# A change to a kernel

A Trainium2 kernel in raw Bass for eight cores. Each change is traced through the code before it is run; then its result is given, and at the end why.

## The inputs

From the reference program:

~~~python
kernel_name = 'mk_adaln_ffn_d2_seqx_r4_e9cbd0'
~~~

The reference program's inputs, by name, type and shape, before any split over the cores:

~~~text
x: float32 [64, 64, 1024]
cond_128: float32 [64, 128]
fside_S_0: float32 [64]
L0_cond_W0: float32 [128, 128]
L0_cond_b0: float32 [128]
L0_cond_W1: float32 [128, 128]
L0_cond_b1: float32 [128]
L0_cond_W2: float32 [128, 8]
L0_cond_b2: float32 [8]
L0_cond_weight: float32 [8, 64, 64, 1]
L0_cond_bias_k: float32 [8, 64]
L0_ffn_A: float32 [64, 16, 1024]
L0_ffn_B: float32 [64, 1024, 16]
L0_ffn_Wr: float32 [64, 1024]
L1_cond_weight: float32 [64, 16, 9]
L1_cond_c_weight: float32 [64, 128]
L1_ffn_qw: int32 [1024, 1024]
L1_ffn_sw: float32 []
L1_ffn_bias: float32 [1024]
~~~

## The kernel

This version passes the check below. Parts that the changes do not touch are left out, as marked.

~~~python
import numpy as np
import concourse.bass as bass
from concourse import mybir
from contextlib import ExitStack
NCORES = 8
def adaln_ffn_core(nc, x, xa, mlp, rowvec, mixk, wr, a1, an, b, q, conv_taps, sw, bias, out):
    f32, f32r, bf16, i32 = mybir.dt.float32, mybir.dt.float32r, mybir.dt.bfloat16, mybir.dt.int32
    ALU, ACT, AX = mybir.AluOpType, mybir.ActivationFunctionType, mybir.AxisListType
    P = 128
    T, _, L = x.shape
    NG, CG = 4, 16
    C = NG * CG
    BT = P // C
    NB = BT * T
    NK = rowvec.shape[1] - C - P - T
    ROWS = T * P
    E = HID = P
    LC = L // P
    KX = wr.shape[1] // LC
    JC = an.shape[0]
    R = JC * P // KX
    D = NO = L
    HALF = 512
    KH = JC // 2
    SCALING = 32.0 / R
    LOWEST = -3.4028234663852886e38
    PH = P // CG
    M = L // PH
    PAD = 4
    NQ = 2
    OG = C // NG
    assert M == P and PH * OG == P and BT == 2 and NB * C == ROWS == HALF and D == 2 * HALF and JC * P == 2 * HALF
    EMB, W0, B0, W1, B1, W2 = 0, NB, NB + HID, NB + HID + 1, NB + 2 * HID + 1, NB + 2 * HID + 2
    B2, FSIDE, SEL, OF = 0, NK, NK + C, NK + C + P
    WK = 0
    CW = WK + C * NK
    OWN = CW + C
    DIAG = OWN + BT
    BIAS_K = DIAG + NK
    BIAS_OWN = BIAS_K + P
    MIXK = BIAS_OWN + NK
    with ExitStack() as ctx:
        base = -(-nc.sbuf_base // 64) * 64
        SIZE = {f32: 4, f32r: 4, i32: 4, bf16: 2}
        free = [base]
        def sb(name, shape, dt=f32, at=free):
            size = SIZE[dt]
            for n in shape[1:]:
                size *= n
            here = at[0]
            at[0] += -(-size // 32) * 32
            return nc.alloc_sbuf_tensor_at(name, shape, dt, offset=here)
        xb_at = [free[0]]
        xb = sb("xb", [P, T, L])
        xb_end = free[0]
        NRAW = 4
# ... lines 57 to 79 left out
        NLATE = 3
        early_at = [b_hi_end - NLATE * D * 4]
        early2_at = [b_lo_end - NLATE * D * 2]
        slots3_at = [free[0]]
# ... lines 84 to 95 left out
        assert free[0] <= nc.sbuf_usable_end
        x_hi = sb("x_hi", [P, LC, ROWS], f32r, xt_at)
        x_lo = sb("x_lo", [P, LC, ROWS], f32r, xt_at)
        assert xt_at[0] <= xt_end
        slots_at, slots2_at = [b_hi_end - JC * D * 4], [b_lo_end - JC * D * 2]
        slots = (raw + [sb(f"slot{i}", [P, L], f32, slots_at) for i in range(JC - NLATE)]
                 + [sb(f"slot{i}", [P, L], f32, slots2_at) for i in range(JC - NLATE, JC - NLATE + 2)]
                 + [sb(f"slot{i}", [P, L], f32, slots3_at) for i in range(JC - NLATE + 2, JC - NLATE + 4)]
                 + [sb(f"slot{JC - NLATE + 4}", [P, L], f32, slots4_at)])
        assert slots3_at[0] <= taps_end and slots4_at[0] <= x1_ph_end
        assert slots_at[0] <= b_hi_end - NLATE * D * 4 and slots2_at[0] <= b_lo_end - NLATE * D * 2
        q_hi = sb("q_hi", [P, LC, NO], f32r, late_at)
        runs_hi = sb("runs_hi", [P, BT * NG, M + 1], f32r, late_at)
        runs_lo = sb("runs_lo", [P, BT * NG, M + 1], bf16, late_at)
        z = sb("z", [P, PH, P], f32, late_at)
        z_hi = [sb("z_hi0", [P, PH, P], f32r, late_at), sb("z_hi1", [P, PH, P], f32r, raw_at)]
        z_lo = [sb("z_lo0", [P, PH, P], f32r, late_at), sb("z_lo1", [P, PH, P], f32r, raw_at)]
        taps_raw = sb("taps_raw", [P, NQ, NG, P], f32, runs_at)
        assert late_at[0] <= late_end
        wr_parts = sb("wr_parts", [P, LC, 2 * KX], f32r, xb_at)
        wr_raw = sb("wr_raw", [P, LC, KX], f32, xb_at)
        bias_terms = sb("bias_terms", [P, T, P], f32, xb_at)
        sc_t = sb("sc_t", [P, ROWS], f32, xb_at)
        agg_w = sb("agg_w", [P, T, P], f32, xb_at)
        prod = sb("prod", [P, 2, C, NK], f32, xb_at)
        assert xb_at[0] <= xb_end
        bias_hi = sb("bias_hi", [P, T, P], f32r, stage_at)
        ones_r = sb("ones_r", [P, P], f32r, stage_at)
        assert stage_at[0] <= stage_end
        mlp_sb = sb("mlp_sb", [P, NB + 2 * HID + 2 + NK], f32, early_at)
        mixk_sb = sb("mixk_sb", [P, MIXK], f32, early_at)
        rowvec_sb = sb("rowvec_sb", [NB, NK + C + P + T], f32, early_at)
        h_mlp = sb("h_mlp", [HID, 2, NB], f32, early_at)
        ones = sb("ones", [P, P], f32, early_at)
        l_max = sb("l_max", [NB, 1], f32, early_at)
        l_sum = sb("l_sum", [NB, 1], f32, early_at)
        l_inv = sb("l_inv", [NB, 1], f32, early_at)
        l_exp = sb("l_exp", [NB, NK], f32, early_at)
        l_of = sb("l_of", [NB, T, NK], f32, early_at)
        att = sb("att", [P, T, NK], f32, early_at)
        att_diag = sb("att_diag", [P, T, NK], f32, early_at)
        att_own = sb("att_own", [P, T], f32, early_at)
        agg_sum = sb("agg_sum", [P, 2, C], f32, early_at)
        rsw = sb("rsw", [P, KX], f32, early_at)
        warm = sb("warm", [P, 1], f32, early_at)
        assert early_at[0] <= b_hi_end
        s_pre = sb("s_pre", [P, T, KX], f32, early2_at)
        s_all = sb("s_all", [P, T, KX], f32, early2_at)
        best = sb("best", [P, T, 2, 8], f32, early2_at)
        b_own_terms = sb("b_own_terms", [P, T, NK], f32, early2_at)
        b_own = sb("b_own", [P, T], f32, early2_at)
        rsw_all = sb("rsw_all", [P, KX], f32, early2_at)
        e_sum = sb("e_sum", [P, T], f32, early2_at)
        e_inv = sb("e_inv", [P, T], f32, early2_at)
        gates = sb("gates", [P, T, P // KX, KX], f32, early2_at)
        ctx_own = sb("ctx_own", [NB, C], f32, early2_at)
        filler = sb("filler", [P, HALF], bf16, early2_at)
        assert early2_at[0] <= b_lo_end
        s_cut = prod[:, 0, :, :].rearrange("p c k -> p (c k)")[:, 0:T * KX].rearrange("p (t k) -> p t k", k=KX)
        s_rest = prod[:, 1, :, :].rearrange("p c k -> p (c k)")[:, 0:T * KX].rearrange("p (t k) -> p t k", k=KX)
        s_exp = prod[:, 0, :, :].rearrange("p c k -> p (c k)")[:, T * KX:2 * T * KX].rearrange("p (t k) -> p t k", k=KX)
        ctx_rows = nc.dram_tensor("ctx_rows", [NB, C], f32, kind="Internal").ap()
        x1_phases = nc.dram_tensor("x1_phases", [T, PH, P, M], f32, kind="Internal").ap()
        ps = ctx.enter_context(nc.psum_tensor("ps", [P, 8, HALF], f32))
        P0 = (0, 1, 2, 3)
        SC_T, SMALL, AGG_B = 4, 5, 7
        MLP, LOGITS, ATT, CTX = 0, 2 * NB, 2 * NB + NK, 2 * NB + (1 + T) * NK
        P1 = (6, 7, 0, 4)
        SC, RSW, G_T = 0, T * KX, 1
        MIX = ((2, 3, 4, 5), (6, 7, 0, 1), (6, 7, 0, 1), (6, 7, 0, 1))
        X1 = ((2, 3), (4, 5), (2, 3), (0, 1))
        X1_USER = (None, None, 0, None)
        Z = (4, 6)
        Y = (0, 1)
        YCUT = [((0, HALF), (HALF, HALF))] * T
        def sem(name):
            return ctx.enter_context(nc.semaphore(name))
        mlp_in, rowvec_in, mixk_in = sem("mlp_in"), sem("rowvec_in"), sem("mixk_in")
        x_in = [sem(f"x_in{t}") for t in range(T)]
        wr_in, taps_in, bias_in = sem("wr_in"), sem("taps_in"), sem("bias_in")
        raw_in = [sem(f"raw_in{i}") for i in range(len(slots))]
        zeroed, consts, filler_sb = sem("zeroed"), sem("consts"), sem("filler_sb")
        hid_ps, hid_sb, logits_ps, att_ps = sem("hid_ps"), sem("hid_sb"), sem("logits_ps"), sem("att_ps")
        soft, soft_exp, l_of_sb, att_sb, att_own_sb = sem("soft"), sem("soft_exp"), sem("l_of_sb"), sem("att_sb"), sem("att_own_sb")
        x_hi_sb, x_lo_sb = sem("x_hi_sb"), sem("x_lo_sb")
        a0_first_sb = sem("a0_first_sb")
        a0_hi_sb, a1_hi_sb, a0_lo_sb, a1_lo_sb = sem("a0_hi_sb"), sem("a1_hi_sb"), sem("a0_lo_sb"), sem("a1_lo_sb")
        step_ps, p_ps, p_hi_sb, p_lo_sb = sem("step_ps"), sem("p_ps"), sem("p_hi_sb"), sem("p_lo_sb")
        mix_step, agg_w_sb, agg_hi_sb, agg_lo_sb = sem("mix_step"), sem("agg_w_sb"), sem("agg_hi_sb"), sem("agg_lo_sb")
        ones_r_sb, bias_hi_sb, bias_lo_sb = sem("ones_r_sb"), sem("bias_hi_sb"), sem("bias_lo_sb")
        bias_terms_sb, agg_b_ps, agg_b_sb = sem("bias_terms_sb"), sem("agg_b_ps"), sem("agg_b_sb")
        ctx_ps, ctx_sb, ctx_out, ctx_in = sem("ctx_ps"), sem("ctx_sb"), sem("ctx_out"), sem("ctx_in")
        b_own_step = sem("b_own_step")
        wr_hi_sb, wr_lo_sb, rsw_sb, rs_sb = sem("wr_hi_sb"), sem("wr_lo_sb"), sem("rsw_sb"), sem("rs_sb")
        sc_t_ps, sc_t_sb, s_pre_ps, s_pre_sb, sc_ps = (sem("sc_t_ps"), sem("sc_t_sb"), sem("s_pre_ps"), sem("s_pre_sb"),
                                                       sem("sc_ps"))
        gate_step, gate_exp, gates_sb, g_t_ps, g_t_sb = (sem("gate_step"), sem("gate_exp"), sem("gates_sb"),
                                                         sem("g_t_ps"), sem("g_t_sb"))
        b_hi_sb, b_lo_sb, q_sb = sem("b_hi_sb"), sem("b_lo_sb"), sem("q_sb")
        taps_hi_sb, taps_lo_sb = sem("taps_hi_sb"), sem("taps_lo_sb")
        h_ps, h_lead, h_sum, hg_sb = sem("h_ps"), sem("h_lead"), sem("h_sum"), sem("hg_sb")
        hg_hi_sb, hg_lo_sb = sem("hg_hi_sb"), sem("hg_lo_sb")
        x1_ps, x1_ph_sb, x1_sb, x1_bias = sem("x1_ps"), sem("x1_ph_sb"), sem("x1_sb"), sem("x1_bias")
        x1_phases_in = [sem(f"x1_phases_in{t}") for t in range(T)]
        runs_in = [sem(f"runs_in{t}") for t in range(T)]
        runs_zeroed, runs_hi_sb, runs_lo_sb = sem("runs_zeroed"), sem("runs_hi_sb"), sem("runs_lo_sb")
        conv_ps, z_step, z_sb, z_hi_sb, z_lo_sb = (sem("conv_ps"), sem("z_step"), sem("z_sb"), sem("z_hi_sb"),
                                                   sem("z_lo_sb"))
        y_ps, y_sb, y_out = sem("y_ps"), sem("y_sb"), sem("y_out")
        LOADS = [(("xa", 0), 4), (("xa", 1), 5), (("xa", 2), 6), (("xa", 3), 7), (("xa", 4), 8), (("xa", 5), 9),
                 (("xa", 6), 10), (("xa", 7), 0), (("a1", 0), 1), (("a1", 1), 2), (("a1", 2), 3), (("a1", 3), 4),
                 (("an", 0), 5), (("an", 1), 6), (("an", 2), 7), (("an", 3), 8),
                 (("an", 4), 0), (("an", 5), 1), (("an", 6), 2), (("an", 7), 3)]
        LOADS += [(("b", 0), 11), (("b", 1), 12), (("b", 2), 13), (("b", 3), 0), (("b", 4), 1), (("b", 5), 2),
                  (("b", 6), 3), (("b", 7), 11)]
        LOADS += [(("q", n), n % NRAW) for n in range(LC)]
        ORDER = [load for load, _ in LOADS]
        SLOT = dict(LOADS)
        SOURCE = {"xa": xa, "a1": a1, "an": an, "b": b, "q": q}
        def users(which, n):
            place = ORDER.index((which, n))
            return [load for load in ORDER[:place] if SLOT[load] == SLOT[which, n]]
        def raw_of(which, n):
            return slots[SLOT[which, n]]
        def raw_arrived(which, n):
            return raw_in[SLOT[which, n]], 16 * (len(users(which, n)) + 1)
        def upper(plane):
            return plane.bitcast(bf16).rearrange("p (n two) -> p n two", two=2)[:, :, 1]
        def a_lo_of(c):
            return a_lo[:, c, :]
        def a1_raw(c):
            return raw_of("a1", c // 2)[:, c % 2 * HALF:(c % 2 + 1) * HALF]
        def pair(t, half):
            at = MIX[t][2 * half]
            return ps[:, at:at + 2, :].rearrange("p k n -> p (k n)").rearrange("p (c u n) -> p c u n", u=2, n=P)
        block = ctx.enter_context(nc.Block())
        @block.sync
        def _(sp):
            def raw_free(which, n):
                if which == "xa":
                    sp.wait_ge(x_lo_sb, n + 1)
                    sp.wait_ge(a0_lo_sb, n + 1)
                elif which == "a1":
                    sp.wait_ge(a1_lo_sb, 2 * n + 2)
                elif which == "an":
                    sp.wait_ge(rs_sb, n + 1)
                elif which == "b":
                    sp.wait_ge(b_lo_sb, n + 1)
                else:
                    sp.wait_ge(q_sb, n + 1)
            def load(which, n):
                if users(which, n):
                    raw_free(*users(which, n)[-1])
                slot = SLOT[which, n]
                dst = slots[slot][:, :]
                sp.dma_start(dst.bitcast(i32) if which == "q" else dst, SOURCE[which][n, :, :]).then_inc(raw_in[slot], 16)
            sp.dma_start(mlp_sb[:, :], mlp).then_inc(mlp_in, 16)
            load("xa", 0)
            sp.dma_start(rowvec_sb[:, :], rowvec).then_inc(rowvec_in, 16)
            load("xa", 1)
            load("xa", 2)
            sp.dma_start(mixk_sb[:, :], mixk).then_inc(mixk_in, 16)
            load("xa", 3)
            load("xa", 4)
            sp.dma_start(wr_raw[:, :, :].rearrange("p c k -> p (c k)"), wr).then_inc(wr_in, 16)
            for c in range(5, LC):
                load("xa", c)
            for n in range(LC // 2):
                load("a1", n)
            for n in range(4):
                load("an", n)
            for n in range(3):
                load("b", n)
            sp.wait_ge(ctx_sb, 1)
            sp.dma_start(ctx_rows, ctx_own[:, :]).then_inc(ctx_out, 16)
            for n in range(4, JC):
                load("an", n)
            sp.wait_ge(ctx_out, 16)
            for n in range(3, 7):
                load("b", n)
            sp.wait_ge(sc_t_ps, 1)
            sp.dma_start(xb[:, 0, :], x[0, :, :]).then_inc(x_in[0], 16)
            sp.wait_ge(rsw_sb, 1)
            sp.wait_ge(agg_b_ps, 1)
            sp.dma_start(xb[:, 1, :], x[1, :, :]).then_inc(x_in[1], 16)
            sp.wait_ge(sc_ps, 1)
            sp.wait_ge(agg_lo_sb, T)
            sp.dma_start(xb[:, 2, :], x[2, :, :]).then_inc(x_in[2], 16)
            load("b", 7)
            sp.wait_ge(gates_sb, 1 + P // KX)
            sp.dma_start(xb[:, 3, :], x[3, :, :]).then_inc(x_in[3], 16)
            sp.dma_start(taps_raw[:, :, :, :].rearrange("p q g n -> p (q g n)"), conv_taps).then_inc(taps_in, 16)
            sp.dma_start(sw_bc[:, :], sw.broadcast_to([P, 1])).then_inc(bias_in, 16)
            sp.dma_start(bias_bc[:, :], bias.broadcast_to([P, NO])).then_inc(bias_in, 16)
            sp.dma_start(ctx_bc[:, :], ctx_rows.rearrange("(one b) o -> one (b o)", one=1)
                         .broadcast_to([P, NB * C])).then_inc(ctx_in, 16)
            for n in range(LC):
                load("q", n)
            def to_runs(t):
                sp.wait_ge(x1_ph_sb, 2 * (t + 1))
                sp.dma_start(x1_phases[t].rearrange("h r m -> r h m"), x1_ph[:, :, :]).then_inc(x1_phases_in[t], 16)
                if t == 0:
                    sp.wait_ge(runs_zeroed, 2)
                else:
                    sp.wait_ge(runs_lo_sb, BT * t)
                sp.wait_ge(x1_phases_in[t], 16)
                for lo, m0 in ((0, 1), (PAD, 0)):
                    sp.dma_start(runs[lo * CG:(lo + PAD) * CG, :, m0:m0 + M],
                                 x1_phases[t, PAD - lo:2 * PAD - lo, :, :].rearrange("h (c a) m -> (h c) a m", c=CG)).then_inc(runs_in[t], 16)
            def store(t):
                for h in range(2):
                    sp.wait_ge(y_sb, 2 * t + h + 1)
                    hs = slice(h * HALF, (h + 1) * HALF)
                    sp.dma_start(out[t, :, hs], xb[:, t, hs]).then_inc(y_out, 16)
            for t in range(T):
                to_runs(t)
            for t in range(T):
                store(t)
            sp.wait_ge(y_out, 16 * 2 * T)
        @block.gpsimd
        def _(pool):
            pool.memset(ident[:, :], 0.0).then_inc(zeroed, 1)
            pool.wait_ge(zeroed, 1)
            pool.affine_select(out=ident[:, :], in_=ident[:, :], compare_op=ALU.not_equal, fill=1.0,
                               base=0, pattern=[[-1, P]], channel_multiplier=1).then_inc(consts, 1)
            pool.memset(ones[:, :], 1.0).then_inc(consts, 1)
            def add_bias(t):
                pool.wait_ge(x1_sb, 2 * (t + 1))
                pool.tensor_tensor(xb[:, t, :], xb[:, t, :], bias_bc[:, :], ALU.add).then_inc(x1_bias, 1)
            pool.wait_ge(mixk_in, 16)
            pool.wait_ge(att_own_sb, 2)
            pool.tensor_tensor(bias_terms[:, :, :], mixk_sb[:, BIAS_K:BIAS_K + P].unsqueeze(1).broadcast_to([P, T, P]),
                               att_own[:, :].unsqueeze(2).broadcast_to([P, T, P]), ALU.mult).then_inc(bias_terms_sb, 1)
            pool.wait_ge(bias_in, 32)
            for t in range(T):
                add_bias(t)
        @block.scalar
        def _(act):
            act.wait_ge(consts, 1)
            act.activation(warm[:, :], ident[:, 0:1], ACT.Gelu)
            act.wait_ge(mlp_in, 16)
            for n, at in enumerate((B0, B1)):
                act.wait_ge(hid_ps, n + 1)
                act.activation(h_mlp[:, n, :], ps[:, SMALL, MLP + n * NB:MLP + (n + 1) * NB], ACT.Gelu,
                               bias=mlp_sb[:, at:at + 1]).then_inc(hid_sb, 1)
            def xa_lead(c):
                act.wait_ge(*raw_arrived("xa", c))
                act.activation(x_hi[:, c, :], raw_of("xa", c)[:, 0:ROWS], ACT.Copy).then_inc(x_hi_sb, 1)
                if c >= 1:
                    act.activation(a_hi[:, c, :], raw_of("xa", c)[:, ROWS:ROWS + HALF], ACT.Copy).then_inc(a0_hi_sb, 1)
            def a_lead(c):
                if c < LC - 1:
                    act.wait_ge(step_ps, c + 1)
                else:
                    act.wait_ge(p_ps, T)
                act.wait_ge(*raw_arrived("a1", c // 2))
                act.activation(a_hi[:, c, :], a1_raw(c), ACT.Copy).then_inc(a1_hi_sb, 1)
            def row_sum(n):
                act.wait_ge(*raw_arrived("an", n))
                act.activation(raw_of("an", n)[:, :], raw_of("an", n)[:, :], ACT.Copy,
                               accum_out=rs_t[:, n:n + 1]).then_inc(rs_sb, 1)
            def p_lead(half, t):
                act.wait_ge(p_ps, T * half + t + 1)
                act.activation(p_hi[:, t, half * HALF:(half + 1) * HALF], ps[:, (P0, P1)[half][t], :],
                               ACT.Copy).then_inc(p_hi_sb, 1)
            def agg_lead(t):
                act.wait_ge(agg_w_sb, t + 1)
                act.activation(agg_hl[:, t, 0, :], agg_w[:, t, :], ACT.Copy).then_inc(agg_hi_sb, 1)
            def b_lead(n):
                act.wait_ge(*raw_arrived("b", n))
                if n == 0:
                    act.wait_ge(a1_lo_sb, LC)
                elif n <= 4:
                    act.wait_ge(rs_sb, n)
                if n >= JC - NLATE:
                    act.wait_ge(sc_ps, 1)
                act.activation(b_hi[:, n, :], raw_of("b", n)[:, :], ACT.Copy).then_inc(b_hi_sb, 1)
            def q_float(n):
                act.wait_ge(*raw_arrived("q", n))
                act.activation(q_hi[:, n, :], raw_of("q", n)[:, :].bitcast(i32), ACT.Copy).then_inc(q_sb, 1)
            def hg_lead(t, half):
                act.wait_ge(hg_sb, 2 * t + half + 1)
                act.activation(hg_hi[:, half * KH:(half + 1) * KH, t * P:(t + 1) * P], stage[:, half, :, :],
                               ACT.Copy).then_inc(hg_hi_sb, 1)
            def runs_lead(t):
                act.wait_ge(runs_in[t], 32)
                if t >= 1:
                    act.wait_ge(conv_ps, BT * t)
                for bt in range(BT):
                    gs = slice(bt * NG, (bt + 1) * NG)
                    act.activation(runs_hi[:, gs, :], runs[:, gs, :], ACT.Copy).then_inc(runs_hi_sb, 1)
            def z_lead(t):
                act.wait_ge(z_sb, BT * (t + 1))
                if t >= 2:
                    act.wait_ge(y_ps, 2 * (t - 1))
                for h in range(2):
                    hs = slice(h * PH // 2, (h + 1) * PH // 2)
                    act.activation(z_hi[t % 2][:, hs, :], z[:, hs, :], ACT.Copy).then_inc(z_hi_sb, 1)
            xa_lead(0)
            xa_lead(1)
            act.activation(warm[:, :], ident[:, 0:1], ACT.Exp)
            xa_lead(2)
            xa_lead(3)
            act.wait_ge(soft, 3)
            act.activation(l_exp[:, :], l_exp[:, :], ACT.Exp, accum_out=l_sum[:, :]).then_inc(soft_exp, 1)
            xa_lead(4)
            act.wait_ge(wr_in, 16)
            act.activation(wr_parts[:, :, 0:KX], wr_raw[:, :, :], ACT.Copy).then_inc(wr_hi_sb, 1)
            xa_lead(5)
            xa_lead(6)
            xa_lead(7)
            act.wait_ge(consts, 2)
            act.activation(ones_r[:, :], ones[:, :], ACT.Copy).then_inc(ones_r_sb, 1)
            a_lead(0)
            a_lead(1)
            a_lead(2)
            act.wait_ge(bias_terms_sb, 1)
            act.activation(bias_hi[:, :, :], bias_terms[:, :, :], ACT.Copy).then_inc(bias_hi_sb, 1)
            agg_lead(0)
            a_lead(3)
            act.wait_ge(sc_t_ps, 1)
            act.activation(sc_t[:, :], ps[:, SC_T, :], ACT.Copy).then_inc(sc_t_sb, 1)
            a_lead(4)
            row_sum(0)
            agg_lead(1)
            a_lead(5)
            row_sum(1)
            a_lead(6)
            agg_lead(2)
            a_lead(7)
            row_sum(2)
            p_lead(0, 0)
            p_lead(0, 1)
            agg_lead(3)
            p_lead(0, 2)
            p_lead(0, 3)
# ... lines 432 to 478 left out
        def _(dve):
            dve.memset(filler[:, :], 1.0).then_inc(filler_sb, 1)
            def xa_rest(c):
                dve.wait_ge(x_hi_sb, c + 1)
                dve.tensor_tensor(x_lo[:, c, :], raw_of("xa", c)[:, 0:ROWS], x_hi[:, c, :].bitcast(f32),
                                  ALU.subtract).then_inc(x_lo_sb, 1)
                if c == 0:
                    dve.wait_ge(a0_first_sb, 1)
                else:
                    dve.wait_ge(a0_hi_sb, c)
                dve.tensor_tensor(a_lo_of(c), raw_of("xa", c)[:, ROWS:ROWS + HALF], a_hi[:, c, :].bitcast(f32),
                                  ALU.subtract).then_inc(a0_lo_sb, 1)
            def a_rest(c):
                dve.wait_ge(a1_hi_sb, c + 1)
                dve.tensor_tensor(a_lo_of(c), a1_raw(c), a_hi[:, c, :].bitcast(f32), ALU.subtract).then_inc(a1_lo_sb, 1)
            def mix_terms(t):
                kernels = mixk_sb[:, WK:WK + C * NK].rearrange("p (o k) -> p o k", k=NK)
                dve.tensor_tensor(prod[:, t % 2, :, :], kernels, att[:, t, :].unsqueeze(1).broadcast_to([P, C, NK]),
                                  ALU.mult).then_inc(mix_step, 1)
            def mix_sum(t):
                dve.wait_ge(mix_step, 2 * t + 1)
                dve.tensor_reduce(agg_sum[:, t % 2, :], prod[:, t % 2, :, :], AX.X, ALU.add).then_inc(mix_step, 1)
                dve.wait_ge(mix_step, 2 * t + 2)
                dve.tensor_tensor(agg_w[:, t, :].rearrange("p (c b g) -> p c b g", b=BT, g=NG),
                                  agg_sum[:, t % 2, :].rearrange("p (c g) -> p c g", g=NG).unsqueeze(2).broadcast_to([P, CG, BT, NG]),
                                  mixk_sb[:, OWN:OWN + BT].unsqueeze(1).unsqueeze(3).broadcast_to([P, CG, BT, NG]),
                                  ALU.mult).then_inc(agg_w_sb, 1)
            def agg_rest(t):
                dve.wait_ge(agg_hi_sb, t + 1)
                dve.tensor_tensor(agg_hl[:, t, 1, :], agg_w[:, t, :], agg_hl[:, t, 0, :].bitcast(f32),
                                  ALU.subtract).then_inc(agg_lo_sb, 1)
            def p_rest(half, t):
                ks = slice(half * HALF, (half + 1) * HALF)
                dve.wait_ge(p_hi_sb, T * half + t + 1)
                dve.tensor_tensor(p_lo[:, t, ks], ps[:, (P0, P1)[half][t], :], p_hi[:, t, ks].bitcast(f32),
                                  ALU.subtract).then_inc(p_lo_sb, 1)
# ... lines 515 to 528 left out
            def gated(t):
                ts = slice(t * P, (t + 1) * P)
                for half in range(2):
                    dve.wait_ge(h_sum, 2 * t + half + 1)
                    dve.tensor_tensor(stage[:, half, :, :], stage[:, half, :, :],
                                      g_t[:, ts].unsqueeze(1).broadcast_to([P, KH, P]), ALU.mult).then_inc(hg_sb, 1)
            def hg_rest(t):
                for half in range(2):
                    cs, ts = slice(half * KH, (half + 1) * KH), slice(t * P, (t + 1) * P)
                    dve.wait_ge(hg_hi_sb, 2 * t + half + 1)
                    dve.tensor_tensor(hg_lo[:, cs, ts], stage[:, half, :, :], hg_hi[:, cs, ts].bitcast(f32),
                                      ALU.subtract).then_inc(hg_lo_sb, 1)
            def b_rest(n):
                dve.wait_ge(b_hi_sb, n + 1)
                if n == JC - NLATE:
                    dve.wait_ge(g_t_ps, 1)
                dve.tensor_tensor(b_lo[:, n, :], raw_of("b", n)[:, :], b_hi[:, n, :].bitcast(f32),
                                  ALU.subtract).then_inc(b_lo_sb, 1)
            def x1_half(t, h):
                xs = xb[:, t, h * HALF:(h + 1) * HALF]
                dve.wait_ge(x1_ps, 2 * t + h + 1)
                dve.wait_ge(x_in[t], 16)
                if t >= 1 and h == 0:
                    dve.wait_ge(x1_phases_in[t - 1], 16)
                dve.scalar_tensor_tensor(out=x1_ph[:, :, h * HALF // PH:(h + 1) * HALF // PH].rearrange("p h m -> p m h"),
                                         in0=ps[:, X1[t][h], :].rearrange("p (m h) -> p m h", h=PH), scalar=SCALING,
                                         in1=xs.rearrange("p (m h) -> p m h", h=PH),
                                         op0=ALU.mult, op1=ALU.add).then_inc(x1_ph_sb, 1)
                dve.scalar_tensor_tensor(out=xs, in0=ps[:, X1[t][h], :], scalar=SCALING, in1=xs,
                                         op0=ALU.mult, op1=ALU.add).then_inc(x1_sb, 1)
            def runs_rest(t):
                for bt in range(BT):
                    gs = slice(bt * NG, (bt + 1) * NG)
                    dve.wait_ge(runs_hi_sb, BT * t + bt + 1)
                    dve.tensor_tensor(runs_lo[:, gs, :], runs[:, gs, :], runs_hi[:, gs, :].bitcast(f32),
                                      ALU.subtract).then_inc(runs_lo_sb, 1)
            def z_sum(t):
                for bt in range(BT):
                    n = BT * t + bt
                    parts = ps[:, Z[bt]:Z[bt] + 2, :].rearrange("p k n -> p (k n)").rearrange(
                        "p (g q h o) -> p q g h o", g=NG, q=2, h=PH)
                    zs = z[:, :, :].rearrange("p h (o b g) -> p b g h o", b=BT, g=NG)[:, bt, :, :, :]
                    add = ctx_bc[:, n * C:(n + 1) * C].rearrange("p (g o) -> p g o", g=NG).unsqueeze(2).broadcast_to(
                        [P, NG, PH, OG])
                    dve.wait_ge(conv_ps, n + 1)
                    if t >= 1 and bt == 0:
                        dve.wait_ge(z_lo_sb, 2 * t)
                    dve.tensor_tensor(zs, parts[:, 0, :, :, :], add, ALU.add).then_inc(z_step, 1)
                    dve.wait_ge(z_step, n + 1)
                    dve.tensor_tensor(zs, parts[:, 1, :, :, :], zs, ALU.add).then_inc(z_sb, 1)
            def z_rest(t):
                for h in range(2):
                    hs = slice(h * PH // 2, (h + 1) * PH // 2)
                    dve.wait_ge(z_hi_sb, 2 * t + h + 1)
                    dve.tensor_tensor(z_lo[t % 2][:, hs, :], z[:, hs, :], z_hi[t % 2][:, hs, :].bitcast(f32),
                                      ALU.subtract).then_inc(z_lo_sb, 1)
            def result(t):
                dve.wait_ge(x1_bias, t + 1)
                for h in range(2):
                    xs = xb[:, t, h * HALF:(h + 1) * HALF]
                    dve.wait_ge(y_ps, 2 * t + h + 1)
                    dve.scalar_tensor_tensor(out=xs, in0=ps[:, Y[h], :], scalar=sw_bc[:, 0:1], in1=xs,
                                             op0=ALU.mult, op1=ALU.add).then_inc(y_sb, 1)
            dve.wait_ge(*raw_arrived("xa", 0))
            dve.tensor_copy(a_hi[:, 0, :], raw_of("xa", 0)[:, ROWS:ROWS + HALF]).then_inc(a0_first_sb, 1)
            xa_rest(0)
            dve.wait_ge(rowvec_in, 16)
            dve.wait_ge(logits_ps, 1)
            dve.tensor_tensor(l_exp[:, :], ps[0:NB, SMALL, LOGITS:LOGITS + NK], rowvec_sb[:, B2:B2 + NK], ALU.add).then_inc(soft, 1)
            dve.wait_ge(soft, 1)
            dve.tensor_reduce(l_max[:, :], l_exp[:, :], AX.X, ALU.max).then_inc(soft, 1)
            dve.wait_ge(soft, 2)
            dve.tensor_scalar(out=l_exp[:, :], in0=l_exp[:, :], scalar1=l_max[:, 0:1], scalar2=None,
                              op0=ALU.subtract).then_inc(soft, 1)
            xa_rest(1)
            xa_rest(2)
            xa_rest(3)
            dve.wait_ge(soft_exp, 1)
            dve.reciprocal(l_inv[:, :], l_sum[:, :]).then_inc(soft, 1)
            dve.wait_ge(soft, 4)
            dve.scalar_tensor_tensor(out=l_of[:, :, :], in0=l_exp[:, :].unsqueeze(1).broadcast_to([NB, T, NK]), scalar=l_inv[:, 0:1],
                                     in1=rowvec_sb[:, OF:OF + T].unsqueeze(2).broadcast_to([NB, T, NK]),
                                     op0=ALU.mult, op1=ALU.mult).then_inc(l_of_sb, 1)
            xa_rest(4)
            dve.wait_ge(wr_in, 16)
            dve.tensor_reduce(rsw[:, :], wr_raw[:, :, :].rearrange("p c k -> p k c"), AX.X, ALU.add).then_inc(rsw_sb, 1)
            dve.wait_ge(att_ps, 1)
            dve.tensor_copy(att[:, :, :], ps[:, SMALL, ATT:ATT + T * NK].rearrange("p (t k) -> p t k", k=NK)).then_inc(att_sb, 1)
            dve.wait_ge(mixk_in, 16)
            dve.wait_ge(att_sb, 1)
            dve.tensor_tensor(att_diag[:, :, :], att[:, :, :],
                              mixk_sb[:, DIAG:DIAG + NK].unsqueeze(1).broadcast_to([P, T, NK]), ALU.mult).then_inc(att_own_sb, 1)
            dve.tensor_tensor(b_own_terms[:, :, :], att[:, :, :],
                              mixk_sb[:, BIAS_OWN:BIAS_OWN + NK].unsqueeze(1).broadcast_to([P, T, NK]), ALU.mult).then_inc(b_own_step, 1)
            xa_rest(5)
            dve.wait_ge(att_own_sb, 1)
            dve.tensor_reduce(att_own[:, :], att_diag[:, :, :], AX.X, ALU.add).then_inc(att_own_sb, 1)
            dve.wait_ge(b_own_step, 1)
            dve.tensor_reduce(b_own[:, :], b_own_terms[:, :, :], AX.X, ALU.add).then_inc(b_own_step, 1)
            dve.wait_ge(wr_hi_sb, 1)
            dve.tensor_tensor(wr_parts[:, :, KX:2 * KX], wr_raw[:, :, :], wr_parts[:, :, 0:KX].bitcast(f32),
                              ALU.subtract).then_inc(wr_lo_sb, 1)
            dve.wait_ge(ctx_ps, 1)
            dve.tensor_tensor(ctx_own[:, :], ps[0:NB, SMALL, CTX:CTX + C], rowvec_sb[:, FSIDE:FSIDE + C], ALU.add).then_inc(ctx_sb, 1)
            xa_rest(6)
            mix_terms(0)
            xa_rest(7)
            mix_sum(0)
            mix_terms(1)
            a_rest(0)
            a_rest(1)
            agg_rest(0)
            mix_sum(1)
            mix_terms(2)
            a_rest(2)
            a_rest(3)
            agg_rest(1)
            mix_sum(2)
            mix_terms(3)
# ... lines 648 to 758 left out
        def _(pe):
            def keep_clock(n):
                for _ in range(n):
                    pe.matmul(ps[:, P1[0], :], filler[:, 0:P], filler[:, :], start=True, stop=True)
            def hidden_part(bank, c, t, part, first, final):
                w, v = (x_hi, x_lo, x_hi)[part], (a_hi[:, c, :], upper(a_hi[:, c, :]), a_lo_of(c))[part]
                w = w[:, c, t * P:(t + 1) * P]
                if part >= 1:
                    w = upper(w)
                return pe.matmul(ps[:, bank, :], w, v,
                                 start=(first and part == 0), stop=(final and part == 2))
            def step(c):
                steps(range(c, c + 1))
            def steps(chunks):
                for part, c in ((part, c) for part in range(3) for c in chunks):
                    if part == 0:
                        pe.wait_ge(x_hi_sb, c + 1)
                        if c == 0:
                            pe.wait_ge(a0_first_sb, 1)
                        else:
                            pe.wait_ge(a0_hi_sb, c)
                    elif part == 1:
                        pe.wait_ge(x_lo_sb, c + 1)
                    else:
                        pe.wait_ge(a0_lo_sb, c + 1)
                    for t in range(T):
                        last = hidden_part(P0[t], c, t, part, c == 0, c == LC - 1)
                        if c == LC - 1 and part == 2:
                            last.then_inc(p_ps, 1)
                    if c < LC - 1 and part == 2:
                        last.then_inc(step_ps, 1)
            def step_lead(c):
                pe.wait_ge(x_hi_sb, c + 1)
                pe.wait_ge(a0_hi_sb, c)
                for t in range(T):
                    hidden_part(P0[t], c, t, 0, False, False)
            def step_rest(c):
                pe.wait_ge(x_lo_sb, c + 1)
                pe.wait_ge(a0_lo_sb, c + 1)
                for part in (1, 2):
                    for t in range(T):
                        last = hidden_part(P0[t], c, t, part, False, c == LC - 1)
                        if c == LC - 1 and part == 2:
                            last.then_inc(p_ps, 1)
                if c < LC - 1:
                    last.then_inc(step_ps, 1)
            def quarter_leads(t):
                for c in range(LC):
                    if t == 0:
                        pe.wait_ge(a1_hi_sb, c + 1)
                    hidden_part(P1[t], c, t, 0, c == 0, False)
            def quarter_rests(t):
                for c in range(LC):
                    if t == 0:
                        pe.wait_ge(a1_lo_sb, c + 1)
                    hidden_part(P1[t], c, t, 1, False, False)
                    last = hidden_part(P1[t], c, t, 2, False, c == LC - 1)
                last.then_inc(p_ps, 1)
            def scores_t(c):
                for part, v in enumerate((x_hi, x_lo)):
                    last = pe.matmul(ps[:, SC_T, :], wr_parts[:, c, :], v[:, c, :],
                                     start=(c == 0 and part == 0), stop=(c == LC - 1 and part == 1))
                if c == LC - 1:
                    last.then_inc(sc_t_ps, 1)
            def mixed(t):
                for odd in range(2):
                    at = odd * 2 * P
                    for n in range(odd, JC, 2):
                        pe.matmul(ps[:, MIX[t][n // 2], at:at + 2 * P], p_hi[:, t, n * P:(n + 1) * P],
                                  agg_hl[:, t, :, :].rearrange("p u n -> p (u n)"), start=True, stop=False)
                    for n in range(odd, JC, 2):
                        last = pe.matmul(ps[:, MIX[t][n // 2], at:at + P], p_lo[:, t, n * P:(n + 1) * P], upper(agg_hl[:, t, 0, :]),
                                         start=False, stop=True)
                        if odd == 1:
                            last.then_inc(h_ps, 1)
            def project_part(t, part, h, c):
                ts, hs = slice(t * P, (t + 1) * P), slice(h * HALF, (h + 1) * HALF)
                w = (hg_hi[:, c, ts], upper(hg_lo[:, c, ts]), upper(hg_hi[:, c, ts]))[part]
                v = (b_hi[:, c, hs], upper(b_hi[:, c, hs]), b_lo[:, c, hs])[part]
                return pe.matmul(ps[:, X1[t][h], :], w, v, start=(part == 0 and c == 0), stop=(part == 2 and c == JC - 1))
            def project_leads(t):
                for h in range(2):
                    if X1_USER[t] is not None:
                        pe.wait_ge(x1_sb, 2 * X1_USER[t] + h + 1)
                    for c in range(JC):
                        if h == 0 and c % KH == 0:
                            pe.wait_ge(hg_hi_sb, 2 * t + c // KH + 1)
                        if h == 0 and t == 0:
                            pe.wait_ge(b_hi_sb, c + 1)
                        project_part(t, 0, h, c)
            def project_rests(t):
                pe.wait_ge(hg_lo_sb, 2 * t + 2)
                for h in range(2):
                    for c in range(JC):
                        if h == 0 and t == 0:
                            pe.wait_ge(b_lo_sb, c + 1)
                        project_part(t, 1, h, c)
                        last = project_part(t, 2, h, c)
                    last.then_inc(x1_ps, 1)
# ... lines 858 to 881 left out
                    hs = slice(h * HALF, (h + 1) * HALF)
                    if t >= 1:
                        pe.wait_ge(y_sb, 2 * (t - 1) + h + 1)
                    else:
                        pe.wait_ge(x1_sb, 2 * (T - 1) + h + 1)
                    for c in range(LC):
                        if h == 0 and c % (LC // 2) == 0:
                            pe.wait_ge(z_hi_sb, 2 * t + c // (LC // 2) + 1)
                        pe.matmul(ps[:, Y[h], :], z_hi[t % 2][:, c, :], q_hi[:, c, hs], start=(c == 0), stop=False)
                pe.wait_ge(z_lo_sb, 2 * t + 2)
                for at in YCUT[t]:
                    for c in range(LC):
                        last = pe.matmul(ps[:, Y[at[0] // HALF], at[0] % HALF:at[0] % HALF + at[1]],
                                         upper(z_lo[t % 2][:, c, :]), upper(q_hi[:, c, at[0]:at[0] + at[1]]),
                                         start=False, stop=(c == LC - 1))
                    last.then_inc(y_ps, 1)
            pe.wait_ge(filler_sb, 1)
            keep_clock(5)
            pe.wait_ge(mlp_in, 16)
            pe.matmul(ps[:, SMALL, MLP:MLP + NB], mlp_sb[:, W0:W0 + HID], mlp_sb[:, EMB:EMB + NB], start=True, stop=True).then_inc(hid_ps, 1)
            keep_clock(1)
            pe.wait_ge(hid_sb, 1)
            pe.matmul(ps[:, SMALL, MLP + NB:MLP + 2 * NB], mlp_sb[:, W1:W1 + HID], h_mlp[:, 0, :], start=True, stop=True).then_inc(hid_ps, 1)
            keep_clock(2)
            pe.wait_ge(hid_sb, 2)
            pe.matmul(ps[0:NB, SMALL, LOGITS:LOGITS + NK], h_mlp[:, 1, :], mlp_sb[:, W2:W2 + NK], start=True, stop=True).then_inc(logits_ps, 1)
            keep_clock(4)
            step(0)
            step(1)
            steps(range(2, 4))
            pe.wait_ge(mixk_in, 16)
            pe.matmul(ps[0:NB, SMALL, CTX:CTX + C], mlp_sb[:, EMB:EMB + NB], mixk_sb[:, CW:CW + C], start=True, stop=True).then_inc(ctx_ps, 1)
            pe.wait_ge(rowvec_in, 16)
            pe.wait_ge(l_of_sb, 1)
            pe.matmul(ps[:, SMALL, ATT:ATT + T * NK], rowvec_sb[:, SEL:SEL + P], l_of[:, :, :].rearrange("p t k -> p (t k)"),
                      start=True, stop=True).then_inc(att_ps, 1)
            for c in range(4, LC):
                step_lead(c)
            pe.wait_ge(wr_lo_sb, 1)
            for c in range(LC):
                pe.wait_ge(x_lo_sb, c + 1)
                scores_t(c)
            for c in range(4, LC):
                step_rest(c)
            quarter_leads(0)
            pe.wait_ge(consts, 1)
            pe.wait_ge(sc_t_sb, 1)
            for t in range(T):
                last = pe.transpose(ps[:, SC_T, t * P:(t + 1) * P], sc_t[:, t * P:(t + 1) * P], ident[:, :])
            last.then_inc(s_pre_ps, 1)
            pe.wait_ge(ones_r_sb, 1)
            pe.wait_ge(bias_hi_sb, 1)
            pe.matmul(ps[:, AGG_B, :], ones_r[:, :], bias_hi[:, :, :].rearrange("p t n -> p (t n)"), start=True, stop=False)
            pe.wait_ge(bias_lo_sb, 1)
            pe.matmul(ps[:, AGG_B, :], ones_r[:, :], bias_lo[:, :, :].rearrange("p t n -> p (t n)"),
                      start=False, stop=True).then_inc(agg_b_ps, 1)
            quarter_rests(0)
            pe.wait_ge(agg_b_sb, 1)
            quarter_leads(1)
            pe.wait_ge(hid_sb, 2)
            pe.wait_ge(att_sb, 1)
            pe.wait_ge(ctx_sb, 1)
            pe.wait_ge(rsw_sb, 1)
            pe.wait_ge(s_pre_sb, 1)
# ... lines 946 to 994 left out
def kernel(x, cond_128, fside_S_0, L0_cond_W0, L0_cond_b0, L0_cond_W1, L0_cond_b1, L0_cond_W2, L0_cond_b2,
# ... lines 996 to 999 left out
    P = 128
    x = np.asarray(x)
    batches, C, L = x.shape
    NB = batches // NCORES
    T = NB * C // P
    LC = L // P
    cond = np.asarray(cond_128)
    A, B, Wr, q = np.asarray(L0_ffn_A), np.asarray(L0_ffn_B), np.asarray(L0_ffn_Wr), np.asarray(L1_ffn_qw)
    KX, R, D = A.shape
    JC = KX * R // P
    NK = L0_cond_bias_k.shape[0]
    HALF = JC * P // 2
    an = A.transpose(1, 0, 2).reshape(JC * P, L)
    at = an.reshape(2, HALF, LC, P).transpose(0, 2, 3, 1)
    a1 = at[1].reshape(LC // 2, 2, P, HALF).transpose(0, 2, 1, 3).reshape(LC // 2, P, 2 * HALF)
    b = B.transpose(2, 0, 1).reshape(JC, P, D)
    wr = Wr.reshape(KX, LC, P).transpose(2, 1, 0).reshape(P, LC * KX)
    PH = L // P
    qt = q.reshape(q.shape[0], P, PH).transpose(2, 1, 0)
    w = np.asarray(L1_cond_weight)
    CO, CG, TAPS = w.shape
    NG, BT = C // CG, P // C
    wk = np.asarray(L0_cond_weight).reshape(NK, NG, CG, NG, CG).transpose(4, 3, 2, 1, 0)
    wk = np.broadcast_to(wk[:, None], (CG, BT, NG, CG, NG, NK)).reshape(P, C * NK)
    own = np.zeros((CG, BT, NG, BT), np.float32)
    diag = np.zeros((CG, BT, NG, NK), np.float32)
    bias_rows = np.zeros((CG, BT, NG, CG, BT, NG), np.float32)
    bias_own = np.asarray(L0_cond_bias_k).reshape(NK, NG, CG).transpose(2, 1, 0)
    bias_own = np.broadcast_to(bias_own[:, None], (CG, BT, NG, NK)).reshape(P, NK)
    for bt in range(BT):
        own[:, bt, :, bt] = 1
        for k in range(NK):
            diag[k, bt, 0, k] = 1
            bias_rows[k, bt, 0, :, bt, :] = np.asarray(L0_cond_bias_k)[k].reshape(NG, CG).T
    mixk = np.concatenate([wk, np.asarray(L1_cond_c_weight).T, own.reshape(P, BT), diag.reshape(P, NK),
                           bias_rows.reshape(P, P), bias_own], 1)
    sel = np.zeros((T, BT, CG, BT, NG), np.float32)
    of = np.zeros((T, BT, T), np.float32)
    for bt in range(BT):
        sel[:, bt, :, bt, :] = 1
    for t in range(T):
        of[t, :, t] = 1
    rowvec = np.concatenate([np.tile(np.asarray(L0_cond_b2), (NB, 1)), np.tile(np.asarray(fside_S_0), (NB, 1)),
                             sel.reshape(NB, P), of.reshape(NB, T)], 1)
    padded = np.zeros((CO, CG, PH - 1 + 2 * PH), w.dtype)
    padded[:, :, PH - 1:PH - 1 + TAPS] = w
    p, s, h = np.arange(PH)[:, None, None], np.arange(2)[None, :, None], np.arange(PH)[None, None, :]
    bands = padded[:, :, s * PH + p - h + PH - 1].reshape(NG, CO // NG, CG, PH, 2, PH)
    bands = bands.transpose(3, 2, 4, 0, 5, 1).reshape(P, 2 * NG * P)
    shared = {"rowvec": rowvec, "mixk": mixk, "wr": wr, "a1": a1, "an": an.reshape(JC, P, L), "b": b, "q": qt,
              "conv_taps": bands, "sw": np.asarray(L1_ffn_sw).reshape(1, 1), "bias": np.asarray(L1_ffn_bias)[None, :]}
    shared = {name: np.ascontiguousarray(v) for name, v in shared.items()}
    inputs = []
    for core in range(NCORES):
        mine = slice(core * NB, (core + 1) * NB)
        mlp = np.concatenate([cond[mine].T, np.asarray(L0_cond_W0), np.asarray(L0_cond_b0)[:, None],
                              np.asarray(L0_cond_W1), np.asarray(L0_cond_b1)[:, None], np.asarray(L0_cond_W2)], 1)
        rows = x[mine].reshape(T, BT, NG, CG, L).transpose(0, 3, 1, 2, 4).reshape(T * P, L)
        xa = np.concatenate([rows.T.reshape(LC, P, T * P), at[0]], 2)
        inputs.append({"x": np.ascontiguousarray(rows.reshape(T, P, L)), "xa": np.ascontiguousarray(xa),
                       "mlp": np.ascontiguousarray(mlp), **shared})
    nc = bacc.Bacc("TRN2", target_bir_lowering=False)
    aps = {name: nc.dram_tensor(name, v.shape, mybir.dt.from_np(v.dtype), kind="ExternalInput").ap()
           for name, v in inputs[0].items()}
    out = nc.dram_tensor("out", (T, P, L), mybir.dt.float32, kind="ExternalOutput").ap()
    adaln_ffn_core(nc, out=out, **aps)
    res = run_bass_kernel_spmd(nc, inputs, core_ids=list(range(NCORES)))
    return np.concatenate([r["out"].reshape(T, CG, BT, NG, L).transpose(0, 2, 3, 1, 4).reshape(NB, C, L) for r in res.results], 0)
~~~

## The check

Each version is built for the chip and then run in the instruction-level simulator with its race detector on. The run must end, and the outputs must be finite and agree with the reference within bounds. A version can fail by a data race, a semaphore race, a deadlock, NaN or inf, wrong values, a read of memory that it has not written, or a refusal by the build. The simulator fills memory that was never written with NaN and refuses most reads of bytes that still belong to an earlier tile.

## Change 1, to the kernel above

~~~diff
--- before.py
+++ after.py
@@ -3,7 +3,7 @@
 from concourse import mybir
 from contextlib import ExitStack
 NCORES = 8
-def adaln_ffn_core(nc, x, xa, mlp, rowvec, mixk, wr, a1, an, b, q, conv_taps, sw, bias, out):
+def adaln_ffn_core(nc, x, xa, mlp, mixrow, wr, a1, an, b, q, conv_taps, sw, bias, out):
     f32, f32r, bf16, i32 = mybir.dt.float32, mybir.dt.float32r, mybir.dt.bfloat16, mybir.dt.int32
     ALU, ACT, AX = mybir.AluOpType, mybir.ActivationFunctionType, mybir.AxisListType
     P = 128
@@ -12,7 +12,7 @@
     C = NG * CG
     BT = P // C
     NB = BT * T
-    NK = rowvec.shape[1] - C - P - T
+    NK = (mixrow.shape[1] - (C + BT + P) - (C + P + T)) // (C + 3)
     ROWS = T * P
     E = HID = P
     LC = L // P
@@ -123,8 +123,9 @@
         ones_r = sb("ones_r", [P, P], f32r, stage_at)
         assert stage_at[0] <= stage_end
         mlp_sb = sb("mlp_sb", [P, NB + 2 * HID + 2 + NK], f32, early_at)
-        mixk_sb = sb("mixk_sb", [P, MIXK], f32, early_at)
-        rowvec_sb = sb("rowvec_sb", [NB, NK + C + P + T], f32, early_at)
+        mixrow_sb = sb("mixrow_sb", [P, mixrow.shape[1]], f32, early_at)
+        mixk_sb = mixrow_sb[:, 0:MIXK]
+        rowvec_sb = mixrow_sb[0:NB, MIXK:]
         h_mlp = sb("h_mlp", [HID, 2, NB], f32, early_at)
         ones = sb("ones", [P, P], f32, early_at)
         l_max = sb("l_max", [NB, 1], f32, early_at)
@@ -170,7 +171,7 @@
         YCUT = [((0, HALF), (HALF, HALF))] * T
         def sem(name):
             return ctx.enter_context(nc.semaphore(name))
-        mlp_in, rowvec_in, mixk_in = sem("mlp_in"), sem("rowvec_in"), sem("mixk_in")
+        mlp_in, mixrow_in = sem("mlp_in"), sem("mixrow_in")
         x_in = [sem(f"x_in{t}") for t in range(T)]
         wr_in, taps_in, bias_in = sem("wr_in"), sem("taps_in"), sem("bias_in")
         raw_in = [sem(f"raw_in{i}") for i in range(len(slots))]
@@ -251,11 +252,10 @@
                 sp.dma_start(dst.bitcast(i32) if which == "q" else dst, SOURCE[which][n, :, :]).then_inc(raw_in[slot], 16)
             sp.dma_start(mlp_sb[:, :], mlp).then_inc(mlp_in, 16)
             load("xa", 0)
-            sp.dma_start(rowvec_sb[:, :], rowvec).then_inc(rowvec_in, 16)
             load("xa", 1)
             load("xa", 2)
-            sp.dma_start(mixk_sb[:, :], mixk).then_inc(mixk_in, 16)
             load("xa", 3)
+            sp.dma_start(mixrow_sb[:, :], mixrow).then_inc(mixrow_in, 16)
             load("xa", 4)
             sp.dma_start(wr_raw[:, :, :].rearrange("p c k -> p (c k)"), wr).then_inc(wr_in, 16)
             for c in range(5, LC):
@@ -322,7 +322,7 @@
             def add_bias(t):
                 pool.wait_ge(x1_sb, 2 * (t + 1))
                 pool.tensor_tensor(xb[:, t, :], xb[:, t, :], bias_bc[:, :], ALU.add).then_inc(x1_bias, 1)
-            pool.wait_ge(mixk_in, 16)
+            pool.wait_ge(mixrow_in, 16)
             pool.wait_ge(att_own_sb, 2)
             pool.tensor_tensor(bias_terms[:, :, :], mixk_sb[:, BIAS_K:BIAS_K + P].unsqueeze(1).broadcast_to([P, T, P]),
                                att_own[:, :].unsqueeze(2).broadcast_to([P, T, P]), ALU.mult).then_inc(bias_terms_sb, 1)
@@ -396,9 +396,9 @@
             act.activation(warm[:, :], ident[:, 0:1], ACT.Exp)
             xa_lead(2)
             xa_lead(3)
+            xa_lead(4)
             act.wait_ge(soft, 3)
             act.activation(l_exp[:, :], l_exp[:, :], ACT.Exp, accum_out=l_sum[:, :]).then_inc(soft_exp, 1)
-            xa_lead(4)
             act.wait_ge(wr_in, 16)
             act.activation(wr_parts[:, :, 0:KX], wr_raw[:, :, :], ACT.Copy).then_inc(wr_hi_sb, 1)
             xa_lead(5)
@@ -592,7 +592,10 @@
             dve.wait_ge(*raw_arrived("xa", 0))
             dve.tensor_copy(a_hi[:, 0, :], raw_of("xa", 0)[:, ROWS:ROWS + HALF]).then_inc(a0_first_sb, 1)
             xa_rest(0)
-            dve.wait_ge(rowvec_in, 16)
+            xa_rest(1)
+            xa_rest(2)
+            xa_rest(3)
+            dve.wait_ge(mixrow_in, 16)
             dve.wait_ge(logits_ps, 1)
             dve.tensor_tensor(l_exp[:, :], ps[0:NB, SMALL, LOGITS:LOGITS + NK], rowvec_sb[:, B2:B2 + NK], ALU.add).then_inc(soft, 1)
             dve.wait_ge(soft, 1)
@@ -600,21 +603,18 @@
             dve.wait_ge(soft, 2)
             dve.tensor_scalar(out=l_exp[:, :], in0=l_exp[:, :], scalar1=l_max[:, 0:1], scalar2=None,
                               op0=ALU.subtract).then_inc(soft, 1)
-            xa_rest(1)
-            xa_rest(2)
-            xa_rest(3)
+            xa_rest(4)
             dve.wait_ge(soft_exp, 1)
             dve.reciprocal(l_inv[:, :], l_sum[:, :]).then_inc(soft, 1)
             dve.wait_ge(soft, 4)
             dve.scalar_tensor_tensor(out=l_of[:, :, :], in0=l_exp[:, :].unsqueeze(1).broadcast_to([NB, T, NK]), scalar=l_inv[:, 0:1],
                                      in1=rowvec_sb[:, OF:OF + T].unsqueeze(2).broadcast_to([NB, T, NK]),
                                      op0=ALU.mult, op1=ALU.mult).then_inc(l_of_sb, 1)
-            xa_rest(4)
             dve.wait_ge(wr_in, 16)
             dve.tensor_reduce(rsw[:, :], wr_raw[:, :, :].rearrange("p c k -> p k c"), AX.X, ALU.add).then_inc(rsw_sb, 1)
             dve.wait_ge(att_ps, 1)
             dve.tensor_copy(att[:, :, :], ps[:, SMALL, ATT:ATT + T * NK].rearrange("p (t k) -> p t k", k=NK)).then_inc(att_sb, 1)
-            dve.wait_ge(mixk_in, 16)
+            dve.wait_ge(mixrow_in, 16)
             dve.wait_ge(att_sb, 1)
             dve.tensor_tensor(att_diag[:, :, :], att[:, :, :],
                               mixk_sb[:, DIAG:DIAG + NK].unsqueeze(1).broadcast_to([P, T, NK]), ALU.mult).then_inc(att_own_sb, 1)
@@ -909,9 +909,8 @@
             step(0)
             step(1)
             steps(range(2, 4))
-            pe.wait_ge(mixk_in, 16)
+            pe.wait_ge(mixrow_in, 16)
             pe.matmul(ps[0:NB, SMALL, CTX:CTX + C], mlp_sb[:, EMB:EMB + NB], mixk_sb[:, CW:CW + C], start=True, stop=True).then_inc(ctx_ps, 1)
-            pe.wait_ge(rowvec_in, 16)
             pe.wait_ge(l_of_sb, 1)
             pe.matmul(ps[:, SMALL, ATT:ATT + T * NK], rowvec_sb[:, SEL:SEL + P], l_of[:, :, :].rearrange("p t k -> p (t k)"),
                       start=True, stop=True).then_inc(att_ps, 1)
@@ -1041,12 +1040,14 @@
         of[t, :, t] = 1
     rowvec = np.concatenate([np.tile(np.asarray(L0_cond_b2), (NB, 1)), np.tile(np.asarray(fside_S_0), (NB, 1)),
                              sel.reshape(NB, P), of.reshape(NB, T)], 1)
+    rowvec = np.concatenate([rowvec, np.zeros((P - NB, rowvec.shape[1]), np.float32)], 0)
+    mixrow = np.concatenate([mixk, rowvec], 1)
     padded = np.zeros((CO, CG, PH - 1 + 2 * PH), w.dtype)
     padded[:, :, PH - 1:PH - 1 + TAPS] = w
     p, s, h = np.arange(PH)[:, None, None], np.arange(2)[None, :, None], np.arange(PH)[None, None, :]
     bands = padded[:, :, s * PH + p - h + PH - 1].reshape(NG, CO // NG, CG, PH, 2, PH)
     bands = bands.transpose(3, 2, 4, 0, 5, 1).reshape(P, 2 * NG * P)
-    shared = {"rowvec": rowvec, "mixk": mixk, "wr": wr, "a1": a1, "an": an.reshape(JC, P, L), "b": b, "q": qt,
+    shared = {"mixrow": mixrow, "wr": wr, "a1": a1, "an": an.reshape(JC, P, L), "b": b, "q": qt,
               "conv_taps": bands, "sw": np.asarray(L1_ffn_sw).reshape(1, 1), "bias": np.asarray(L1_ffn_bias)[None, :]}
     shared = {name: np.ascontiguousarray(v) for name, v in shared.items()}
     inputs = []
~~~

### Trace

1. The diff, in order.
 - Signature: `rowvec` and `mixk` become `mixrow`.
 - `NK` comes from `mixrow.shape[1]`.
 - SBUF: `mixk_sb` and `rowvec_sb` become views of one `mixrow_sb`.
 - Semaphores: `rowvec_in` and `mixk_in` become `mixrow_in`.
 - SP: the two loads become one, after `load("xa", 3)`.
 - Pool: its wait becomes `mixrow_in`.
 - ACT: `xa_lead(4)` moves ahead of `act.wait_ge(soft, 3)`.
 - DVE: `xa_rest(1..3)` move ahead of the read of the logits in bank SMALL = 5, `xa_rest(4)` moves ahead of `soft_exp`, and the waits are renamed.
 - PE: the wait before the CTX matmul is renamed and `rowvec_in` is dropped before ATT.
 - Host: `rowvec` is padded to 128 rows and joined to `mixk`.

2. Is `NK` still right? MIXK = C*NK + C + BT + NK + P + NK, which is (C+2)*NK + C + BT + P. The row part is NK + C + P + T. The sum is (C+3)*NK + (C+BT+P) + (C+P+T). The new expression subtracts both brackets and divides by C+3 = 67, so it gives NK exactly. MIXK is assigned before `mixrow_sb` is created.

3. Do shapes and bytes agree? T = 4, BT = 2, NB = 8. The host adds 120 zero rows to the 8 of `rowvec`, so both pieces have 128 rows. `mixrow_sb[0:NB, MIXK:]` starts at partition 0 and is NK+C+P+T columns wide, the old tile's shape. B2, FSIDE, SEL and OF remain relative to that view. The old `[NB, ...]` tile already took its bytes on every partition, so the joint tile needs no more than the two rounded tiles. Every start is a multiple of 4 bytes for fp32. The space question closes without a sum.

4. Is every read of the joint tile behind its load? DVE has `dve.wait_ge(mixrow_in, 16)` before the B2 read, and the OF and FSIDE reads follow it in its queue. PE has the same wait before the CTX matmul, and ATT with SEL comes later on PE. Pool waits before BIAS_K. One DMA increments the semaphore by 16, and the Trainium skill's "DMA: Bandwidth & Descriptors" says the full 16 means that all data landed. No second DMA shares it, so no increment can stand in for another. This closes.

5. Can SP block before the joint load? Loads xa 0..3 use slots 4..7, none with an earlier user, so `raw_free` is not called. xa 4..7 go to slots 8, 9, 10 and 0, also first users. No wait stands in front.

6. Does the new order deadlock?
 - ACT waits for `hid_ps` 1 and 2, which PE raises from `mlp_sb` alone, then runs `xa_lead(0..4)`, leaving `x_hi_sb` = 5 and `a0_hi_sb` = 4.
 - DVE runs `xa_rest(0)`, then c = 1, needing `x_hi_sb` 2 and `a0_hi_sb` 1, and c = 3, needing 4 and 3. All come from ACT before its `soft` wait.
 - DVE then needs `logits_ps` 1, raised by PE before `step(0)`. It raises `soft` to 1, 2, 3.
 - `xa_rest(4)` needs `x_hi_sb` 5 and `a0_hi_sb` 4, both available. ACT sees `soft` 3 and raises `soft_exp`; DVE raises `soft` to 4 and `l_of_sb` to 1, and PE goes on to ATT.
 No cycle appears. The `soft` values keep their old order and meaning.

7. What did the moved DVE blocks order? PE, before the CTX matmul, runs `step(0)`, `step(1)` and `steps(range(2, 4))`. The last waits for `x_lo_sb` 4 and `a0_lo_sb` 4, reached at the end of `xa_rest(3)`. In the old order DVE reached `xa_rest(3)` only after the logits read. That read had finished too: `dve.wait_ge(soft, 1)` stood behind it, before `xa_rest(1)`. So `x_lo_sb` 4 implied that the logits read was over.

8. Does it still imply that? DVE now raises `x_lo_sb` 4 and `a0_lo_sb` 4 first, and only afterwards runs
 `dve.tensor_tensor(l_exp[:, :], ps[0:NB, SMALL, LOGITS:LOGITS + NK], ...)`.
 PE, with those counts met, finishes `steps(range(2, 4))`, passes `pe.wait_ge(mixrow_in, 16)` and issues
 `pe.matmul(ps[0:NB, SMALL, CTX:CTX + C], ...)`.
 `mixrow_in` gates both engines and orders neither against the other. `logits_ps` orders only the earlier logits matmul before the read. The first PE wait that implies the read is `pe.wait_ge(l_of_sb, 1)`, and it stands after the CTX matmul.

9. Do the two accesses meet? The read covers partitions 0..7 of bank 5, columns 16 to 16+NK. The write covers partitions 0..7 of bank 5 from column 16+5*NK, for 64 columns. The bytes are disjoint, but bank and quadrant are the same. The Trainium skill's "PSUM — Partial Sum Buffer" states that a TensorE write and a VectorE read on one bank × quadrant collide even at different addresses, and asks for a semaphore guard by bank. If the joint load lands after PE has finished its chunk-3 matmuls, both engines are released by the same increment, so an overlap is quite possible. `start=True` clears only the written-bits, so the logits themselves are not overwritten.

10. Could another edge close it? `hid_sb` 2 concerns ACT reads before the logits matmul. `x_hi_sb`, `a0_hi_sb` and `a0_first_sb` come from work ahead of `soft`. `keep_clock` writes bank 6. None carries `soft` >= 1 to PE before CTX, so the suspicion stands.

11. Remaining places. ATT still follows the logits read through `l_of_sb`. The DVE read of ATT waits for `att_ps`, which follows the CTX matmul on PE; matmuls complete in order, so CTX is finished by then. The CTX read waits for `ctx_ps`. The tile's early region is reused by `b_hi` only behind `sc_ps`, and PE waits for `att_sb`, `ctx_sb` and `rsw_sb` on the way there. `kernel` is partly left out; its printed part is consistent.

12. Weighing. Layout, counts and liveness hold. The single fault is the lost edge between the DVE logits read and PE's CTX matmul in bank 5. The missing order holds on every schedule, though actual overlap depends on timing. The forecast is a data race by PSUM bank conflict, met early in the kernel; the values themselves would probably come out right if nothing checked the bank.

Verdict before the run: it fails with a data race (chance of passing: 10 in 100).

### Result

The version failed with a data race.

~~~text
PsumBankConflict: PSUM bank conflict (core 0): PE WRITE(ps) and the earlier DVE READ(ps) both use PSUM bank 5, partitions 0-31, and nothing orders them: the earlier instruction is DVE instruction #11 and engine PE is only synchronized with DVE instructions through #10.
Prior Instruction I-505 : DVE TensorTensor wait:S[logits_ps]>=1 out=[dt.float32@l_exp_111_set:[[8, 8], [1, 8]]] in=[dt.float32@ps_set+2576:[[4096, 8], [1, 8]], dt.float32@mixrow_sb_105_set+722:[[926, 8], [1, 8]]] op=AluOpType.add  update:S[soft]++1
Current Instruction I-977 :  PE Matmult wait:S[mixrow_in]>=16 out=[dt.float32@ps_set+2616:[[4096, 8], [1, 64]]] in=[dt.float32@mixrow_sb_105_set+512:[[926, 128], [1, 64]], dt.float32@mlp_sb_104_set:[[274, 128], [1, 8]]] start_tensor_calc=True stop_tensor_calc=True tile_size=(128, 32) tile_position=(0, 0)  update:S[ctx_ps]++1
~~~

## Trying a fix

Step 8 found this fault. DVE instruction #11 is the logits read, and `x_lo_sb` and `a0_lo_sb` carry PE only through #10, the end of `xa_rest(3)`. PE needs `soft` 1 before its CTX matmul into bank 5; a wait there keeps the moved loads and blocks.

~~~diff
--- before.py
+++ after.py
@@ -911,4 +911,5 @@
             steps(range(2, 4))
             pe.wait_ge(mixrow_in, 16)
+            pe.wait_ge(soft, 1)
             pe.matmul(ps[0:NB, SMALL, CTX:CTX + C], mlp_sb[:, EMB:EMB + NB], mixk_sb[:, CW:CW + C], start=True, stop=True).then_inc(ctx_ps, 1)
             pe.wait_ge(l_of_sb, 1)
~~~

The logits read itself raises `soft` to 1, so the CTX matmul now follows it. The second increment comes after DVE's own wait for the first, so the count stays ordered. DVE reaches the read from `logits_ps`, the joint load and chunks 0 to 3, none of which needs CTX, so no cycle forms. A second lost edge in a left-out part is the remaining, small risk. Chance of passing: 93 in 100.

The patched version passed the check.

The run confirms that the added wait orders the CTX matmul after the logits read and that no deadlock follows; the patched version was not run on a chip. The patch cures the fault and keeps the joint load and the moved blocks. Another place to mend is the later `pe.wait_ge(l_of_sb, 1)`, which could stand before the CTX matmul.

## Why change 1 failed

The rule is in the Trainium skill's page "PSUM — Partial Sum Buffer": two engines on one bank × quadrant collide even at other columns. By that page an overlap on a chip raises an error notification, and the colliding read mostly returns wrong data. Before the change, the logits add and its `soft` waits stood ahead of `xa_rest(1)`, so the counts that PE awaited in `step(1)` already proved the read over.

The trace in hindsight. Steps 7 to 9 decided it, and they hold. One side claim is false. Step 6 says of `hid_ps` 1 and 2 "which PE raises from `mlp_sb` alone"; the second matmul also reads `h_mlp[:, 0, :]` behind `pe.wait_ge(hid_sb, 1)`. ACT raises that count after `hid_ps` 1, so no cycle follows. The remark in step 12 that the values would probably come out right can hold only where the two accesses do not overlap, since a colliding read on a chip mostly gets wrong data.

The message also bears out the layout of steps 2 and 3: MIXK = 66*8 + 64 + 2 + 128 = 722, plus 8 + 64 + 128 + 4 = 204, makes the 926 columns printed. The patched version keeps the joint load and the reordered blocks, so its pass settles the doubts about values, shapes and deadlock for the simulator, and with them the part of `kernel` that was left out.

To carry over. When blocks are moved past a PSUM access on one engine, list the waits elsewhere that used those blocks' increments as proof that the access was over. Check every later access by another engine to the same bank and quadrant, even at disjoint columns.
